# A change to a kernel

A Trainium2 kernel in raw Bass. Each change is traced through the code before it is run; then its result is given, and at the end why.

## The inputs

From the reference program:

~~~python
kernel_name = 'mk_flamingo_gated_d4_seqx_r8_9f570c'
~~~

The reference program's inputs, by name, type and shape:

~~~text
x: float32 [4, 512, 128]
ctx_1024: float32 [4, 154, 128]
mask_BxS2_bf1: bool [4, 154]
g_xattn: float32 [4]
g_ffn: float32 [4]
L0_xattn_Wq: float32 [128, 128]
L0_xattn_Wk: float32 [128, 128]
L0_xattn_Wv: float32 [128, 128]
L0_xattn_Wo: float32 [128, 128]
L0_xattn_q_norm_w: float32 [8]
L0_xattn_k_norm_w: float32 [8]
L0_ffn_gate_w: float32 [128, 8]
L0_ffn_gate_b: float32 [8]
L0_ffn_w1: float32 [8, 128, 512]
L0_ffn_b1: float32 [8, 512]
L0_ffn_w2: float32 [8, 512, 128]
L0_ffn_b2: float32 [8, 128]
L1_xattn_Wq: float32 [128, 1024]
L1_xattn_bq: float32 [1024]
L1_xattn_Wk: float32 [128, 1024]
L1_xattn_bk: float32 [1024]
L1_xattn_Wv: float32 [128, 1024]
L1_xattn_bv: float32 [1024]
L1_xattn_Wo: float32 [1024, 128]
L1_xattn_bo: float32 [128]
L1_xattn_ln_gamma: float32 [128]
L1_xattn_ln_beta: float32 [128]
L1_ffn_gate_w: float32 [128, 8]
L1_ffn_gate_up_w: float32 [8, 128, 512]
L1_ffn_down_w: float32 [8, 256, 128]
L2_xattn_Wq: float32 [128, 128]
L2_xattn_bq: float32 [128]
L2_xattn_Wk: float32 [128, 128]
L2_xattn_bk: float32 [128]
L2_xattn_Wv: float32 [128, 128]
L2_xattn_bv: float32 [128]
L2_xattn_Wo: float32 [128, 128]
L2_xattn_bo: float32 [128]
L2_ffn_w_ln1: float32 [128]
L2_ffn_Wq: float32 [128, 1024]
L2_ffn_Wkva: float32 [128, 48]
L2_ffn_Wkvb: float32 [16, 512]
L2_ffn_Wo: float32 [1024, 128]
L2_ffn_w_ln2: float32 [128]
L2_ffn_Wgate: float32 [128, 8]
L2_ffn_expert_bias: float32 [8]
L2_ffn_Wg: float32 [8, 128, 64]
L2_ffn_Wu: float32 [8, 128, 64]
L2_ffn_Wd: float32 [8, 64, 128]
L2_ffn_sWg: float32 [1, 128, 64]
L2_ffn_sWu: float32 [1, 128, 64]
L2_ffn_sWd: float32 [1, 64, 128]
L3_xattn_wq: float32 [8, 8]
L3_xattn_bq: float32 [8]
L3_xattn_wk: float32 [8, 8]
L3_xattn_bk: float32 [8]
L3_xattn_wv: float32 [8, 8]
L3_xattn_bv: float32 [8]
L3_xattn_wo: float32 [128, 128]
L3_xattn_bo: float32 [128]
L3_ffn_gate_w: float32 [16, 128]
L3_ffn_w_gate_up: float32 [16, 128, 128]
L3_ffn_w_down: float32 [16, 64, 128]
L3_ffn_shared_w_gate: float32 [352, 128]
L3_ffn_shared_w_up: float32 [352, 128]
L3_ffn_shared_w_down: float32 [128, 352]
L3_ffn_shared_gate_w: float32 [1, 128]
~~~

## The kernel

This version passes the check below. Parts that the changes do not touch are left out, as marked.

~~~python
from contextlib import ExitStack
import concourse.bass as bass
from concourse import mybir
import numpy as np
F32 = mybir.dt.float32
BF16 = mybir.dt.bfloat16
U8 = mybir.dt.uint8
ALU = mybir.AluOpType
ACT = mybir.ActivationFunctionType
X_AXIS = mybir.AxisListType.X
P = 128
D = 128
B = 4
SEQ = 512
# ... lines 15 to 18 left out
H = 16
# ... lines 20 to 23 left out
class Core:
    def __init__(self, nc, ctx):
# ... lines 26 to 39 left out
        self.quad = self.sb("quad", [P, 4])
# ... lines 41 to 48 left out
        self.psum = ctx.enter_context(nc.psum_tensor("psum", [P, 8, 512], F32))
# ... lines 50 to 53 left out
def setup(core, io, loads):
    nc = core.nc
    with ExitStack() as scope:
# ... lines 57 to 65 left out
        with nc.Block() as block:
# ... lines 67 to 75 left out
            def _(pool):
# ... lines 77 to 91 left out
                nc.gpsimd.memset(core.quad[:], 1.0).then_inc(groups, 1)
# ... lines 93 to 100 left out
                nc.gpsimd.affine_select(out=core.quad[:], in_=core.quad[:], compare_op=ALU.is_ge, fill=0.0, base=0,
                                        pattern=[[-32, 4]], channel_multiplier=1).then_inc(groups, 1)
                pool.wait_ge(groups, 6)
                nc.gpsimd.affine_select(out=core.quad[:], in_=core.quad[:], compare_op=ALU.is_ge, fill=0.0, base=31,
                                        pattern=[[32, 4]], channel_multiplier=-1).then_inc(groups, 1)
                pool.wait_ge(groups, 7)
                nc.gpsimd.tensor_copy(core.ot[:], core.quad[:].unsqueeze(2).to_broadcast([P, 4, 8]))
# ... lines 108 to 127 left out
            def _(dve):
# ... lines 129 to 139 left out
                nc.vector.tensor_copy(core.ctxt[:, :, :, 0:CTX - P], by_batch[:, :, P:CTX].unsqueeze(2).to_broadcast([P, B, 4, CTX - P]))
                nc.vector.tensor_scalar(core.ctxp[:, :, 0:CTX], by_batch, 1.0, None, ALU.mult)
class View:
    def __init__(self, ap):
        self.ap = ap
    def __getitem__(self, key):
        return self.ap[key] if key != slice(None) else self.ap
# ... lines 147 to 157 left out
def rows_rstd(core, name, dve_sem, act_sem, rms=False):
# ... lines 159 to 174 left out
def wide_attention(core, L, w, gate, loaded, n_loads, late_loads, slots_out, slots_gate, router):
    nc, psum = core.nc, core.psum
    DK, G = 64, 2
    NG = H // G
# ... lines 179 to 181 left out
    H0, H1, OV, OUT = 4, 5, 6, 7
    scale = float(DK) ** -0.5
    s = {n: nc.alloc_semaphore(f"{L}_{n}") for n in (
        "bq", "pad", "vec", "xn", "xt_ps", "xt", "q_ps", "q", "k_ps", "k", "v_ps", "v", "sc", "mx", "ex", "rs", "nm", "nt",
        "tr", "pt", "tt_ps", "tt", "pv", "o", "op", "yr", "yvar", "ysd", "bo_ps", "bo", "rvar", "rsd", "summed")}
    back = [nc.alloc_semaphore(f"{L}_back{b}") for b in range(B)]
    with ExitStack() as scope:
# ... lines 189 to 194 left out
        vm = sb("vm", [P, 2, H * DK])
        vt = sb("vt", [P, 2, H * DK])
        negmax = sb("negmax", [P, 2, 2, G, 2])
        total = sb("total", [P, 2, G, QT])
        praw = sb("praw", [P, 3, G, QT, CTX])
        pm = sb("pm", [P, 2, G, QT, MAIN])
        pt4 = sb("pt4", [P, 2, QT, 2 * G, 32])
        pT = sb("pT", [P, 3, G, SEQ])
        tT = sb("tT", [P, SEQ])
        oT = sb("oT", [P, 2, SEQ])
        bq = sb("bqs", [P, NG])
        bo = sb("bos", [1, D])
# ... lines 207 to 215 left out
        with nc.Block() as block:
# ... lines 217 to 222 left out
            def _(pool):
# ... lines 224 to 234 left out
                for n in range(NS):
# ... lines 236 to 243 left out
                    nc.gpsimd.tensor_tensor(pm[:, n % 2].rearrange("p j t k -> p (j t) k"),
                                            praw[:, n % 3, :, :, 0:MAIN].rearrange("p j t k -> p (j t) k"),
                                            inv.unsqueeze(2).to_broadcast([P, G * QT, MAIN]), ALU.mult).then_inc(s["nm"], 1)
                    if n >= 4:
                        pool.wait_ge(s["tt_ps"], n // 2 - 1)
                    i0 = G * (n % 2)
                    for j in range(G):
                        ins = nc.gpsimd.tensor_tensor(pt4[:, n // 2 % 2, :, i0 + j, 0:TAIL], praw[:, n % 3, j, :, MAIN:CTX],
                                                      total[:, n % 2, j, :].unsqueeze(2).to_broadcast([P, QT, TAIL]), ALU.mult)
                    ins.then_inc(s["nt"], 1)
            @block.tensor
            def _(pe):
# ... lines 256 to 264 left out
                def keys(b, i, bank):
                    g0, g1 = key_unit(i)
                    for g in range(g0, g1):
                        last = nc.tensor.matmul(psum[:, bank, (g - g0) * CTX:(g - g0 + 1) * CTX], w["wk"][:, g * P:(g + 1) * P],
                                                core.ctxT[:, b * CTX:(b + 1) * CTX], start=True, stop=True)
                    last.then_inc(s["k_ps"], 1)
                def value(b, i, bank):
                    rows = core.ctxT[:, b * CTX:b * CTX + MAIN] if i < 2 else core.ctxt[:, b].rearrange("p j k -> p (j k)")
                    nc.tensor.matmul(psum[:, bank, :], rows, w["wv"][:, (i % 2) * 512:(i % 2 + 1) * 512], start=True, stop=True).then_inc(s["v_ps"], 1)
                def scores(n, u):
                    b, g = n // NG, n % NG
                    if u == 0:
                        pe.wait_ge(s["q"], n + 1)
                        pe.wait_ge(s["k"], 3 * b + g // 3 + 1)
                    if n:
                        pe.wait_ge(s["ex"], G * QT * (n - 1) + QT * u + QT)
                    for x in range(2):
                        t = 2 * u + x
                        for j in range(G):
                            rows = slice(DK * j, DK * j + DK)
                            last = nc.tensor.matmul(psum[:, 2 * u + j, x * CTX:(x + 1) * CTX], qT[rows, g, t * P:(t + 1) * P], kT[rows, g, :],
                                                    start=True, stop=True)
                    last.then_inc(s["sc"], 1)
                def turned(m):
                    pe.wait_ge(s["nm"], m + 1)
                    if m:
                        pe.wait_ge(s["pt"], 2 * m)
                    for j in range(G):
                        for t in range(QT):
                            last = nc.tensor.transpose(psum[:, H0 + j, t * P:(t + 1) * P], pm[:, m % 2, j, t, :], core.ident[:])
                        last.then_inc(s["tr"], 1)
                def tails(m):
                    pe.wait_ge(s["nt"], m + 1)
                    pe.wait_ge(s["pt"], 2 * m + 2)
                    for t in range(QT):
                        last = nc.tensor.transpose(psum[:, H1, t * P:(t + 1) * P], pt4[:, m // 2 % 2, t].rearrange("p i k -> p (i k)"), core.ident[:])
                    last.then_inc(s["tt_ps"], 1)
                def values(m):
                    b, g = m // NG, m % NG
                    pe.wait_ge(s["pt"], 2 * m + 2)
                    pe.wait_ge(s["tt"], m // 2 + 1)
                    if g == 0:
                        pe.wait_ge(s["v"], 4 * (b + 1))
                    if m:
                        pe.wait_ge(s["o"], m)
# ... lines 310 to 320 stand in the diff
                    if g == 0 and b:
                        pe.wait_ge(s["yr"], b)
                    for t in range(QT):
                        last = nc.tensor.matmul(psum[:, OUT, t * P:(t + 1) * P], oT[:, m % 2, t * P:(t + 1) * P], w["wo"][:, g * P:(g + 1) * P],
                                                start=(g == 0 and t == 0), stop=False, skip_group_check=True)
                    if g == NG - 1:
                        if b == 0:
                            pe.wait_ge(s["bo"], 1)
                        for t in range(QT):
                            last = nc.tensor.matmul(psum[:, OUT, t * P:(t + 1) * P], core.ones[0:1, :], bo[0:1, :],
                                                    start=False, stop=True, skip_group_check=True)
                    last.then_inc(s["op"], 1)
                pe.wait_ge(loaded, 16 * n_loads)
                for i in range(3):
# ... lines 335 to 352 stand in the diff
                        scores(n, 0)
                    if 0 <= n - 2 < NS:
                        m = n - 2
                        if n - 1 + NG < NS:
                            pe.wait_ge(s["q"], n + NG)
                        if g == 2:
                            pe.wait_ge(s["v"], min(4 * (b + 1), 4 * B))
                        if n < NS:
                            if g == 1 and b:
                                pe.wait_ge(s["v"], 4 * b + 3)
                            if g == 3 and b + 1 < B:
                                pe.wait_ge(s["k"], 3 * (b + 1) + 1)
                            if g == 5 and b + 1 < B:
                                pe.wait_ge(s["v"], 4 * (b + 1) + 1)
                            if g == 6 and b + 1 < B:
                                pe.wait_ge(s["k"], 3 * (b + 1) + 2)
                            if g == 7 and b + 1 < B:
                                pe.wait_ge(s["v"], 4 * (b + 1) + 2)
                            if g == 0:
                                pe.wait_ge(s["k"], 3 * (b + 1))
                        if m >= 2:
                            pe.wait_ge(s["tt"], m // 2)
                        if b == B - 1 and g == 3:
                            pe.wait_ge(router.s["xt"], 1)
                        if b == B - 1 and g == 5:
                            pe.wait_ge(router.s["lg"], 1)
                        turned(m)
                    if n < NS:
                        scores(n, 1)
                    if 0 <= n - 4 < NS:
                        values(n - 4)
                    if n < NS:
                        if b + 1 < B:
                            if n >= 2:
                                pe.wait_ge(s["pt"], 2 * (n - 2) + 1)
                            if n == 1:
                                pe.wait_ge(s["q"], NG + 1)
                            if g == 0:
                                rowsT(b + 1, H0)
                            query(n + NG, H0)
                        elif g in (2, 4):
                            pe.wait_ge(s["pt"], 2 * (n - 2) + 1)
                            if g == 2:
                                router.rowsT(pe, 0, xn[:, 1], H0)
                            else:
                                router.logits(pe, 0, router.xnT, H0)
                    if n >= 3 and n % 2 and n - 2 < NS:
                        tails(n - 2)
                    if n < NS:
                        if n >= 2:
# ... lines 403 to 412 stand in the diff
                    if 0 <= n - 5 < NS:
                        output(n - 5)
            @block.scalar
            def _(act):
                act.wait_ge(loaded, 16 * n_loads)
                nc.scalar.activation(bq[:], w["bq"][:], ACT.Copy, scale=scale).then_inc(s["bq"], 1)
                def rows_root(b):
                    act.wait_ge(s["rvar"], b + 1)
                    own = core.std[:, b * QT:(b + 1) * QT]
                    nc.scalar.activation(own, own, ACT.Sqrt).then_inc(s["rsd"], 1)
                def rowsT(b, bank):
                    act.wait_ge(s["xt_ps"], b + 1)
                    if b:
                        act.wait_ge(s["q_ps"], b * NG)
                    nc.scalar.activation(xnT[:], psum[:, bank, :], ACT.Copy).then_inc(s["xt"], 1)
                def query(m, bank):
                    act.wait_ge(s["q_ps"], m + 1)
                    nc.scalar.activation(qT[:, m % NG, :], psum[:, bank, :], ACT.Identity, scale=scale, bias=bq[:, m % NG:m % NG + 1]).then_inc(s["q"], 1)
                def keys(b, i, bank):
                    g0, g1 = key_unit(i)
                    act.wait_ge(s["k_ps"], 3 * b + i + 1)
                    for g in range(g0, g1):
                        ins = nc.scalar.activation(kT[:, g, :], psum[:, bank, (g - g0) * CTX:(g - g0 + 1) * CTX], ACT.Identity, bias=w["bk"][:, g:g + 1])
                    ins.then_inc(s["k"], 1)
                def exps(n, u):
                    act.wait_ge(s["mx"], 2 * n + u + 1)
                    if u == 0:
                        if n >= 3:
                            act.wait_ge(s["nt"], n - 2)
                        if n >= 2:
                            act.wait_ge(s["nt"], n - 1)
                    for j in range(G):
                        for x in range(2):
                            t = 2 * u + x
                            nc.scalar.activation(praw[:, n % 3, j, t, :], psum[:, 2 * u + j, x * CTX:(x + 1) * CTX], ACT.Exp,
                                                 bias=negmax[:, n % 2, u, j, x:x + 1], accum_out=total[:, n % 2, j, t:t + 1]).then_inc(s["ex"], 1)
                def values(m):
                    act.wait_ge(s["pv"], m + 1)
                    if m >= 2:
                        act.wait_ge(s["op"], m - 1)
                    nc.scalar.activation(oT[:, m % 2, :], psum[:, OV, :], ACT.Copy).then_inc(s["o"], 1)
                def root(b):
                    act.wait_ge(s["yvar"], b + 1)
                    nc.scalar.activation(sdv[:], sdv[:], ACT.Sqrt).then_inc(s["ysd"], 1)
# ... lines 457 to 460 left out
                rowsT(0, OUT)
# ... lines 462 to 470 left out
                        values(n - 4)
                    if n < NS and b + 1 < B:
                        if g == 0:
                            rowsT(b + 1, H0)
                        query(n + NG, H0)
                        if g in (2, 5, 7):
                            keys(b + 1, (2, 5, 7).index(g), H1)
                    if b == B - 1 and g == 2:
                        router.rows_out(act, 0, router.xnT[:], H0)
                    if n == 6:
                        rows_root(2)
                    if g == 6 and b:
                        if b == 1:
                            rows_root(3)
                        root(b - 1)
                        if b == B - 2:
                            router.spread_root(act)
                root(B - 1)
            @block.vector
            def _(dve):
                v = Steps(dve, s["vec"], 0, 0)
                def summed(b):
                    dve.wait_ge(back[b], 16 * 2 * QT)
                    pairs = results[b].rearrange("p (k d) -> p k d", d=D)
                    wt = core.slot_wt[:, b * QT:(b + 1) * QT, :].rearrange("p t r -> p (t r)")
                    v.step(nc.vector.tensor_tensor(pairs, pairs, wt.unsqueeze(2).to_broadcast([P, 2 * QT, D]), ALU.mult))
                    v.done()
                    halves = results[b].rearrange("p (t r d) -> p t r d", r=2, d=D)
                    nc.vector.tensor_tensor(y[:], halves[:, :, 0, :], halves[:, :, 1, :], ALU.add).then_inc(s["summed"], 1)
                    dve.wait_ge(s["summed"], b + 1)
                    update_rows(core, v, b, y[:].rearrange("p t d -> p (t d)"), slots_gate, y, parts, mv)
                    nc.vector.tensor_scalar(core.std[:, b * QT:(b + 1) * QT], core.stat[:, b * QT:(b + 1) * QT, 1], LN_EPS, None, ALU.add).then_inc(s["rvar"], 1)
                def normed(b):
                    dve.wait_ge(s["rsd"], b + 1)
                    v.step(nc.vector.reciprocal(core.rstd[:, b * QT:(b + 1) * QT], core.std[:, b * QT:(b + 1) * QT]))
                    v.done()
                    if b >= 3:
                        dve.wait_ge(s["yr"], b - 2)
                    for t in range(QT):
                        n = b * QT + t
                        ins = nc.vector.tensor_scalar(xn[:, b % 3, t, :], core.resid[:, n, :], core.stat[:, n, 0:1], core.rstd[:, n:n + 1],
                                                      ALU.subtract, ALU.mult)
                    ins.then_inc(s["xn"], 1)
                def value(b, i, bank):
# ... lines 515 to 521 stand in the diff
                    dve.wait_ge(s["sc"], 2 * n + u + 1)
                    nc.vector.tensor_reduce(negmax[:, n % 2, u].rearrange("p j x -> p (j x)").rearrange("p (j x) -> p j x", x=2),
                                            psum[:, 2 * u:2 * u + 2, 0:2 * CTX].rearrange("p j (x k) -> p j x k", x=2),
                                            X_AXIS, ALU.max, negate=True).then_inc(s["mx"], 1)
                def inverted(n):
                    dve.wait_ge(s["ex"], G * QT * (n + 1))
                    nc.vector.reciprocal(total[:, n % 2].rearrange("p j t -> p (j t)"), total[:, n % 2].rearrange("p j t -> p (j t)")).then_inc(s["rs"], 1)
                def turned(m):
                    if m >= 3:
                        dve.wait_ge(s["pv"], m - 2)
                    for j in range(G):
                        dve.wait_ge(s["tr"], 2 * m + j + 1)
                        nc.vector.tensor_copy(pT[:, m % 3, j, :], psum[:, H0 + j, :]).then_inc(s["pt"], 1)
                def tails(m):
                    dve.wait_ge(s["tt_ps"], m // 2 + 1)
                    nc.vector.tensor_copy(tT[:], psum[:, H1, :]).then_inc(s["tt"], 1)
                def finished(b, part):
                    if part == 0:
                        dve.wait_ge(s["op"], NG * (b + 1))
                        nc.vector.tensor_tensor(y[:], psum[:, OUT, :].rearrange("p (t d) -> p t d", d=D), xn[:, b % 3], ALU.add).then_inc(s["yr"], 1)
                        dve.wait_ge(s["yr"], b + 1)
                        for t in range(QT):
                            v.step(nc.vector.bn_stats(parts[:, t, :], y[:, t, :]))
                        v.done()
                        for t in range(QT):
                            v.step(nc.vector.bn_aggr(mv[:, t, :], parts[:, t, :]))
                        v.done()
                        nc.vector.tensor_scalar(sdv[:], mv[:, :, 1], LN_EPS, None, ALU.add).then_inc(s["yvar"], 1)
                    if part == 1:
                        dve.wait_ge(s["ysd"], b + 1)
                        v.step(nc.vector.reciprocal(sdv[:], sdv[:]))
                        v.done()
                        for t in range(QT):
                            v.step(nc.vector.tensor_scalar(y[:, t, :], y[:, t, :], mv[:, t, 0:1], sdv[:, t:t + 1], ALU.subtract, ALU.mult))
                        v.done()
                        v.step(nc.vector.tensor_tensor(y[:], y[:], w["gamma"][:].unsqueeze(1).to_broadcast([P, QT, D]), ALU.mult))
                        v.done()
                        v.step(nc.vector.tensor_tensor(y[:], y[:], w["beta"][:].unsqueeze(1).to_broadcast([P, QT, D]), ALU.add))
                        v.done()
                    if part == 2:
                        add_rows(core, v, b, y[:].rearrange("p t d -> p (t d)"), gate, y)
# ... lines 563 to 574 stand in the diff
                        maxima(n, 0)
                    if 0 <= n - 1 < NS:
                        inverted(n - 1)
                    if 0 <= n - 2 < NS:
                        turned(n - 2)
                    if n < NS:
                        maxima(n, 1)
# ... lines 582 to 590 stand in the diff
                        if b == B - 2:
                            router.spread(dve, v)
                    if n == 2:
                        summed(2)
                    if n == 7:
                        normed(2)
                    if n == 11:
                        summed(3)
                    if n == 15:
                        normed(3)
                    if b and g == 7 and b < B:
                        finished(b - 1, 1)
                    if b >= 2 and g == 0:
                        finished(b - 2, 2)
                    if b == B - 1 and g == 1:
                        dve.wait_ge(s["xt_ps"], 2)
                        router.front_first(dve, v, xn[:, 1])
                    if b == B - 1 and g in (4, 5):
                        router.best(dve, v, 0, g - 4, H0)
                finished(B - 1, 0)
                finished(B - 1, 1)
                finished(B - 1, 2)
def add_rows(core, v, b, src, gate, new, base=None):
    rb = core.resid[:, bass.ds(b * QT, QT), :].rearrange("p t d -> p (t d)") if base is None else base
    v.step(core.nc.vector.scalar_tensor_tensor(out=new[:].rearrange("p t d -> p (t d)"), in0=src,
                                               scalar=1.0 if gate is None else core.gate[:, gate:gate + 1],
                                               in1=rb, op0=ALU.mult, op1=ALU.add))
    v.done()
def keep_rows(core, v, b, new, parts, mv, dest=None):
    nc = core.nc
    rb = (dest or core.resid)[:, bass.ds(b * QT, QT), :].rearrange("p t d -> p (t d)")
    for t in range(QT):
        v.step(nc.vector.bn_stats(parts[:, t, :], new[:, t, :]))
    v.done()
    v.step(nc.vector.tensor_scalar(rb, new[:].rearrange("p t d -> p (t d)"), 1.0, None, ALU.mult))
    for t in range(QT):
        v.step(nc.vector.bn_aggr(mv[:, t, :], parts[:, t, :]))
    v.done()
    v.step(nc.vector.tensor_scalar(core.stat[:, bass.ds(b * QT, QT), :], mv[:], 1.0, None, ALU.mult))
    v.done()
def update_rows(core, v, b, src, gate, new, parts, mv):
    add_rows(core, v, b, src, gate, new)
    keep_rows(core, v, b, new, parts, mv)
NK = 5
# ... lines 635 to 638 left out
def narrow_attention(core, L, w, gate, kind, loaded, n_loads, late_loads=(), router=None, dispatch=None):
    nc, psum = core.nc, core.psum
    rope, masked, plain = kind == "rope", kind == "mask", kind == "plain"
    DK, NG, QB = 8, 4, 3
# ... lines 643 to 645 left out
    LANES, OUT, SUMS = 2, 6, 7
    scale = 128.0 ** -0.5 if plain else float(DK) ** -0.5
    s = {n: nc.alloc_semaphore(f"{L}_{n}") for n in (
        "prep", "k_zero", "q_ones", "vz_zero", "bvb", "made", "stats", "sd", "vec", "xn", "xt_ps", "xt", "q_ps", "rms_s", "rms_v",
        "q_raw", "k_raw", "v_ps", "vz", "vt", "q_f", "k_f", "qt_ps", "kt_ps", "qc", "kc", "pen_ps", "pen",
        "bias_ps", "bias", "biased", "sc", "mx", "mt_ps", "mrow", "s2", "pt", "pv", "ov", "on", "out", "added")}
# ... lines 652 to 655 left out
    with ExitStack() as scope:
# ... lines 657 to 665 left out
        vt = sb("vt", [P, B, NG, NG, DK])
        negmax = sb("negmax", [P, 2, 2, NG, 2 * QT])
        mrow = sb("mrow", [2 * NG, 2, SEQ])
        pT = sb("pT", [P, 2 * NG, SEQ])
# ... lines 670 to 714 left out
        with nc.Block() as block:
            @block.sync
            def _(sp):
# ... lines 718 to 721 left out
                def queries_in(f):
# ... lines 723 to 729 left out
                    if f >= QB:
                        sp.dma_start(q4[9:128:32, f % QB, :, :], core.ones[0:1, 0:64].unsqueeze(1).to_broadcast([1, 128, 64])).then_inc(q_in[f], 16)
# ... lines 732 to 742 left out
                sp.dma_start(k4[9:128:32, :, :, :], core.ones[0:1, 0:80].unsqueeze(1).to_broadcast([1, 128, 80])).then_inc(pen_in, 16)
# ... lines 744 to 768 left out
            def _(pool):
                pool.wait_ge(loaded, 16 * n_loads)
                if plain:
                    hm = core.hmask[:].rearrange("p (c j) -> p c j", c=NG).unsqueeze(3).to_broadcast([P, NG, NG, DK])
                    for dst, src in ((wkp[:].rearrange("p j d c -> p c j d"), w["wk"]), (wqp[:].rearrange("p j d c -> p c j d"), w["wq"]),
                                     (wvb[:].rearrange("p (c j) d -> p c j d", c=NG), w["wv"])):
                        nc.gpsimd.tensor_tensor(dst, src[:].unsqueeze(1).unsqueeze(1).to_broadcast([P, NG, NG, DK]), hm, ALU.mult).then_inc(s["prep"], 1)
# ... lines 776 to 785 left out
                if not rope:
                    pool.wait_ge(s["bias"], 2)
                    for b in range(B):
                        pool.wait_ge(s["xn"], b + 1)
                        rows = core.resid[:, b * QT:(b + 1) * QT, :]
                        nc.gpsimd.tensor_tensor(rows, rows, gbo[:].unsqueeze(1).to_broadcast([P, QT, D]), ALU.add).then_inc(s["biased"], 1)
            @block.tensor
            def _(pe):
# ... lines 794 to 821 left out
                def keysT(f, bank):
                    pe.wait_ge(s["k_f"], (2 if masked else 4) * (f + 1))
                    pe.wait_ge(s["vt"], f + 1)
# ... lines 825 to 832 left out
                def first_scores(m):
# ... lines 834 to 838 left out
                    if m == 1:
                        pe.wait_ge(s["vt"], B)
# ... lines 841 to 847 left out
                    for k in range(count):
                        c, t = 2 * half + (off + k) // QT, (off + k) % QT
                        for j in range(NG):
                            rows = slice(32 * j, 32 * j + 32)
# ... lines 852 to 856 left out
                def scores(f, i0, i1):
                    if f >= B:
                        return
                    for i in range(i0, i1):
# ... lines 861 to 877 left out
                        for k in range(count):
                            c, t = 2 * half + (off + k) // QT, (off + k) % QT
                            for j in (2 * h, 2 * h + 1):
                                rows = slice(32 * j, 32 * j + 32)
# ... lines 882 to 884 left out
                def max_rows(p):
                    pe.wait_ge(s["mx"], UNITS // 2 * (p + 1))
                    cols = negmax[:, p // 2 % 2, p % 2].rearrange("p j e -> p (j e)").rearrange("p (x t) -> p t x", t=QT)
                    for t in range(QT):
                        last = nc.tensor.transpose(psum[0:2 * NG, 0, t * P:(t + 1) * P], cols[:, t, :], core.ident[:])
                    last.then_inc(s["mt_ps"], 1)
                def scoresT(b, c):
# ... lines 892 to 896 left out
                    for x in (range(c, c + 1) if c < NG else range(NG)):
                        for j in range(NG):
                            rows = slice(32 * j, 32 * j + 32)
# ... lines 900 to 908 left out
                def products(b, c):
# ... lines 910 to 913 left out
                    if c == 0:
                        pe.wait_ge(s["vz"], b + 1)
                        pe.wait_ge(s["vt"], b + 1)
# ... lines 917 to 920 left out
                    for j in range(NG):
                        x = c * P + 32 * j
                        nc.tensor.matmul(psum[32 * j:32 * j + 32, OUT, :], vz[:, b, x:x + 32] if c < NG else vt[:, b, j].rearrange("p c d -> p (c d)"),
                                         pT[:, (n % 2) * NG + j, :], start=(c == 0), stop=(c == NG))
                def sums(b, c):
# ... lines 926 to 930 left out
                    for j in range(NG):
                        last = nc.tensor.matmul(psum[32 * j:32 * j + 32, SUMS, :], core.oz[:, c, :] if c < NG else core.ot[:].rearrange("p c d -> p (c d)"),
                                                pT[:, (n % 2) * NG + j, :], start=(c == 0), stop=(c == NG))
                    last.then_inc(s["pv"], 1)
                def output(b):
# ... lines 936 to 942 left out
                    for t in range(QT):
                        pe.wait_ge(s["on"], 2 * b + t // 2 + 1)
                        last = nc.tensor.matmul(psum[:, 1, t * P:(t + 1) * P], oT[:, t * P:(t + 1) * P], w["wo"][:], start=True, stop=True)
# ... lines 946 to 973 left out
                if not rope:
                    pe.wait_ge(s["mx"], UNITS)
                    pe.wait_ge(s["bvb"], 1)
                    nc.tensor.matmul(psum[:, OUT, 0:D], bvb[:], w["wo"][:], start=True, stop=True).then_inc(s["bias_ps"], 1)
# ... lines 978 to 1044 left out
            def _(act):
                def filled(x):
                    nc.scalar.activation(q4[:, x].rearrange("p c q -> p (c q)"), core.oneb[:, 0:1].to_broadcast([P, NG * SEQ]), ACT.Copy).then_inc(s["q_ones"], 1)
# ... lines 1048 to 1085 left out
                def exps(b, c):
                    n = SLOTS * b + c
                    if n >= 2:
                        act.wait_ge(s["pv"], n - 1)
                    for j in range(NG):
                        act.wait_ge(s["s2"], NG * n + j + 1)
                        nc.scalar.activation(pT[:, (n % 2) * NG + j, :], psum[:, LANES + j, :], ACT.Exp, scale=scale).then_inc(s["pt"], 1)
                def values(b):
                    if b < 0:
                        return
                    act.wait_ge(s["pv"], SLOTS * (b + 1))
                    if b:
                        act.wait_ge(s["on"], 2 * b)
                    nc.scalar.activation(ov[:], psum[:, OUT, :], ACT.Copy).then_inc(s["ov"], 1)
# ... lines 1100 to 1103 left out
                nc.scalar.activation(vz[:].rearrange("p f e -> p (f e)"), core.oneb[:, 0:1].to_broadcast([P, B * NG * WIDE]), ACT.Copy,
# ... lines 1105 to 1168 left out
            def _(dve):
# ... lines 1170 to 1180 left out
                def contexts(f):
# ... lines 1182 to 1185 left out
                    elif masked:
                        if f:
                            dve.wait_ge(s["k_f"], 2 * f)
                        v.step(nc.vector.tensor_tensor(kraw[:], bank[0:KH, 0:2 * D].rearrange("p (x e) -> p x e", x=2),
                                                       w["bk"][0:KH, :].unsqueeze(1).to_broadcast([KH, 2, D]), ALU.add))
                        v.done()
                        for x in range(2):
                            nc.vector.tensor_tensor(kf[:, f, x].rearrange("p h d -> p (h d)").rearrange("p (j d c) -> p c j d", j=NG, c=NG),
                                                    kraw[:, x].rearrange("p (c j d) -> p c j d", j=NG, c=NG),
                                                    m_f[:, f, x:x + 1].unsqueeze(2).unsqueeze(3).to_broadcast([KH, NG, NG, DK]), ALU.mult).then_inc(s["k_f"], 1)
# ... lines 1196 to 1201 left out
                    nc.vector.tensor_tensor(vt[:, f], bank[:, 384:512].rearrange("p (c j d) -> p j c d", c=NG, j=NG),
                                            core.quad[:].unsqueeze(1).unsqueeze(3).to_broadcast([P, NG, NG, DK]), ALU.mult).then_inc(s["vt"], 1)
# ... lines 1204 to 1226 left out
                def rotated(x, rows, nt, root, cs, sn, wn, done):
# ... lines 1228 to 1232 left out
                    v.step(nc.vector.tensor_tensor(tmp, x, root.unsqueeze(2).to_broadcast(full), ALU.mult))
                    v.done()
                    v.step(nc.vector.tensor_tensor(x, tmp, wn[0:rows, :].unsqueeze(1).to_broadcast(full), ALU.mult))
# ... lines 1236 to 1238 left out
                    bv = tmpb.rearrange("p (t h) d -> p t h d", h=H)
                    shape = [rows, nt, H, DK // 2]
                    cb = cs[0:rows, :, :].unsqueeze(2).to_broadcast(shape)
                    sbn = sn[0:rows, :, :].unsqueeze(2).to_broadcast(shape)
                    lo, hi = slice(0, DK // 2), slice(DK // 2, DK)
                    v.step(nc.vector.tensor_tensor(av[:, :, :, lo], xv[:, :, :, lo], cb, ALU.mult))
                    v.step(nc.vector.tensor_tensor(av[:, :, :, hi], xv[:, :, :, hi], cb, ALU.mult))
                    v.step(nc.vector.tensor_tensor(bv[:, :, :, lo], xv[:, :, :, hi], sbn, ALU.mult))
                    v.step(nc.vector.tensor_tensor(bv[:, :, :, hi], xv[:, :, :, lo], sbn, ALU.mult))
                    v.done()
                    xg = x.rearrange("p (t h) d -> p t (h d)", h=H).rearrange("p t (j d c) -> p t c j d", j=NG, c=NG)
                    ag, bg = (y.rearrange("p t (c j) d -> p t c j d", c=NG) for y in (av, bv))
# ... lines 1251 to 1278 left out
                def normalised(b):
# ... lines 1280 to 1286 left out
                    for x in range(2):
                        cols = slice(x * 256, (x + 1) * 256)
                        nc.vector.tensor_tensor(oT[:, cols], ov[:, cols], rsum[:, cols], ALU.mult).then_inc(s["on"], 1)
# ... lines 1290 to 1309 left out
                if masked:
# ... lines 1311 to 1314 left out
                    v.step(nc.vector.tensor_tensor(pen[:], pen[:], w["pad"][:].unsqueeze(1).to_broadcast([KH, B, 2]), ALU.add))
                    v.done()
                    nc.vector.tensor_copy(pen_w[:], pen[:].rearrange("p b c -> p c b").unsqueeze(2).to_broadcast([KH, 2, H, B])).then_inc(s["made"], 1)
# ... lines 1318 to 1331 left out
                if not rope:
                    dve.wait_ge(s["bias_ps"], 1)
                    nc.vector.tensor_tensor(gbo[:], psum[:, OUT, 0:D], w["bo"][:], ALU.add).then_inc(s["bias"], 1)
# ... lines 1335 to 1377 left out
class Router:
    def __init__(self, core, scope, L, w, E, loaded, n_loads, extra=None, x1=None):
        self.core, self.nc, self.w, self.E = core, core.nc, w, E
# ... lines 1381 to 1404 left out
        core, s = self.core, self.s
# ... lines 1406 to 1423 left out
        nc, core, at0 = self.nc, self.core, 0 if rstd is self.rstd0 else f * QT
# ... lines 1425 to 1448 left out
    def best(self, dve, v, f, r, bank):
        nc, s, E, NL = self.nc, self.s, self.E, self.NL
        le = self.lg[:, :, 0:E]
        revb = self.rev[:].unsqueeze(1).to_broadcast([P, QT, E])
        def across(x):
            return x.unsqueeze(2).to_broadcast([P, QT, E])
        if r == 0:
# ... lines 1456 to 1458 left out
            if "gate_b" in self.w:
                nc.vector.tensor_tensor(self.lg[:], src, self.w["gate_b"][:].unsqueeze(1).to_broadcast([P, QT, E]), ALU.add).then_inc(s["lg"], 1)
# ... lines 1461 to 1484 left out
def experts(router, L, w, gate, items, loaded, n_loads):
    core, E, extra, x1 = router.core, router.E, router.extra, router.x1
    nc, psum = core.nc, core.psum
# ... lines 1488 to 1506 left out
    with ExitStack() as scope:
# ... lines 1508 to 1521 left out
        with nc.Block() as block:
# ... lines 1523 to 1595 left out
            def _(dve):
# ... lines 1597 to 1601 left out
                def across(x):
                    return x.unsqueeze(2).to_broadcast([P, QT, E])
# ... lines 1604 to 1661 left out
class Dispatch:
    GROUPS = ((0, 8), (8, 12), (12, 16))
    def __init__(self, core, scope, L, w, loaded, n_loads, capacity, slots_in, zeroed):
        self.core, self.nc, self.w = core, core.nc, w
# ... lines 1666 to 1678 left out
        self.before = sb("before", [P, 3, E], BF16)
# ... lines 1680 to 1685 left out
        self.rows = sb("rows", [P, QT, D])
# ... lines 1687 to 1707 left out
        core = self.core
# ... lines 1709 to 1731 left out
    def logits_in(self, dve, k, lg, bank):
# ... lines 1733 to 1735 left out
        self.nc.vector.tensor_tensor(lg, self.core.psum[:, bank, 0:n * E].rearrange("p (t e) -> p t e", e=E),
                                     self.w["gate_b"][:].unsqueeze(1).to_broadcast([P, n, E]), ALU.add).then_inc(self.s["lg"], 1)
    def best(self, dve, v, k, lg, tmp):
# ... lines 1739 to 1743 left out
        revb = self.rev[:].unsqueeze(1).to_broadcast([P, n, E])
        def across(x):
            return x.unsqueeze(2).to_broadcast([P, n, E])
# ... lines 1747 to 1786 left out
    def place(self, dve, v, k, tmp, bank):
# ... lines 1788 to 1795 left out
        v.step(nc.vector.tensor_tensor(slot, ranks, self.first[:].unsqueeze(1).to_broadcast([P, n, E]), ALU.add))
# ... lines 1797 to 1831 left out
def sparse_experts(dispatch, L, w, loaded, n_loads, b2, slots_out):
    core, capacity, slots_in = dispatch.core, dispatch.capacity, dispatch.slots_in
    nc, psum = core.nc, core.psum
# ... lines 1835 to 1845 left out
    with ExitStack() as scope:
# ... lines 1847 to 1858 left out
        with nc.Block() as block:
# ... lines 1860 to 1932 left out
            def _(dve):
# ... lines 1934 to 1950 left out
                for e in range(E + 1):
# ... lines 1952 to 1956 left out
                    if e:
# ... lines 1958 to 1961 left out
                        nc.vector.tensor_tensor(ys[:, e - 1, 0:m0, :], bank[:, 0:m0, :],
                                                b2b[:, e - 1, :].unsqueeze(1).to_broadcast([P, m0, D]), ALU.add)
                        nc.vector.tensor_tensor(ys[0:nt, e - 1, mt, :], bank[0:nt, mt, :], b2b[0:nt, e - 1, :], ALU.add).then_inc(s["y"], 1)
def causal_attention(core, L, w, x1, loaded, n_loads, router):
    nc, psum = core.nc, core.psum
    DK, NOPE, ROPE, R = 64, 32, 32, 16
    KEY = ROPE + R
    NG, NQUAD, HB = 8, 4, 4
# ... lines 1970 to 1981 left out
    s = {n: nc.alloc_semaphore(f"{L}_{n}") for n in (
        "var", "sd", "vec", "gvec", "rv", "rms", "const", "wqn", "wt_ps", "wt", "wa_ps", "wp", "wo_ps", "wvo", "xr", "fp", "fr", "krot",
        "qd", "qp", "sc", "mx", "ex", "rs", "nm", "tr", "pt", "pv", "o", "out", "yr")}
# ... lines 1985 to 1990 left out
    with ExitStack() as scope:
# ... lines 1992 to 2009 left out
        pT = sb("pT", [P, 2, 10, HB, P])
# ... lines 2011 to 2019 left out
        def turn_queries(on, v, tmp, t):
            x = qpad[:, t, :, 0:ROPE]
            x0, x1_ = x[:, :, 0::2], x[:, :, 1::2]
            cos = w["cos"][:, t, :].unsqueeze(1).to_broadcast([P, H, ROPE // 2])
            sin = w["sin"][:, t, :].unsqueeze(1).to_broadcast([P, H, ROPE // 2])
# ... lines 2025 to 2045 left out
        with nc.Block() as block:
            @block.gpsimd
            def _(pool):
# ... lines 2049 to 2062 left out
                for n in range(N):
# ... lines 2064 to 2067 left out
                    if u == 4:
                        x = mine.rearrange("p (a k) -> p a k", a=4)
                        ins = nc.gpsimd.tensor_tensor(x, x, inv.unsqueeze(2).to_broadcast([P, 4, 2 * P]), ALU.mult)
                    elif u % 2 == 0:
                        x = mine.rearrange("p (a k) -> p a k", a=2)
                        ins = nc.gpsimd.tensor_tensor(x, x, inv[:, 0:2].unsqueeze(2).to_broadcast([P, 2, SEQ]), ALU.mult)
                    else:
                        x = mine.rearrange("p (a k) -> p a k", a=2)
                        nc.gpsimd.tensor_tensor(x[:, :, 0:3 * P], x[:, :, 0:3 * P], inv[:, 0:2].unsqueeze(2).to_broadcast([P, 2, 3 * P]), ALU.mult)
                        ins = nc.gpsimd.tensor_tensor(x[:, :, 3 * P:], x[:, :, 3 * P:], inv[:, 2:4].unsqueeze(2).to_broadcast([P, 2, P]), ALU.mult)
# ... lines 2078 to 2080 left out
                    if f < B and f:
                        if x == 1:
                            pool.wait_ge(s["fr"], count(k) + 1)
                            pool.wait_ge(s["qp"], QT * (f - 1) + 1)
                            if f >= 2:
                                pool.wait_ge(s["pv"], NQUAD * (f - 1))
# ... lines 2087 to 2093 left out
            def _(pe):
# ... lines 2095 to 2130 left out
                def scores(i):
# ... lines 2132 to 2137 left out
                    if u == 4:
                        for a in range(2):
                            for j in range(2):
                                rows = slice(DK * j, DK * j + DK)
                                nc.tensor.matmul(psum[:, bank + j, 2 * P * a:2 * P * a + 2 * P], qT[rows, 2 * c + a, P:2 * P], kT[rows, b % 2, 0:2 * P],
                                                 start=(a == 0), stop=True, skip_group_check=True)
                        for j in range(2):
                            diag = psum[:, bank + j, :].rearrange("p (a k) -> p a k", a=2)[:, :, P:2 * P]
                            last = nc.tensor.matmul(diag, core.identb[:], future[:], start=False, stop=True, skip_group_check=True)
                    elif u % 2 == 0:
                        g = 2 * c + u // 2
                        for j in range(2):
                            rows = slice(DK * j, DK * j + DK)
                            nc.tensor.matmul(psum[:, bank + j, :], qT[rows, g, 3 * P:SEQ], kT[rows, b % 2, :], start=True, stop=True)
                        for j in range(2):
                            last = nc.tensor.matmul(psum[:, bank + j, 3 * P:SEQ], core.identb[:], future[:, 0, :], start=False, stop=True,
                                                    skip_group_check=True)
                    else:
                        g = 2 * c + u // 2
                        for j in range(2):
                            rows = slice(DK * j, DK * j + DK)
                            nc.tensor.matmul(psum[:, bank + j, 0:3 * P], qT[rows, g, 2 * P:3 * P], kT[rows, b % 2, 0:3 * P], start=True, stop=True)
                        for j in range(2):
                            rows = slice(DK * j, DK * j + DK)
                            nc.tensor.matmul(psum[:, bank + j, 3 * P:SEQ], qT[rows, g, 0:P], kT[rows, b % 2, 0:P], start=False, stop=True,
                                             skip_group_check=True)
                        for j in range(2):
                            last = nc.tensor.matmul(psum[:, bank + j, 2 * P:SEQ], core.identb[:], future[:].rearrange("p a k -> p (a k)"),
                                                    start=False, stop=True, skip_group_check=True)
# ... lines 2167 to 2176 left out
                def values(q):
# ... lines 2178 to 2183 left out
                    for k in range(QT):
                        at0 = SPOT[k] + k if k < 3 else SPOT[3]
                        for j in range(HB):
                            last = nc.tensor.matmul(psum[32 * j:32 * j + 32, VAL, k * P:SEQ], kpad[:, b % 2, k, 0, ROPE:DK],
                                                    pT[:, q % 2, at0:at0 + QT - k, j, :], start=(k == 0), stop=(k == QT - 1), skip_group_check=True)
                    last.then_inc(s["pv"], 1)
                def output(b):
                    pe.wait_ge(s["o"], NQUAD * (b + 1))
                    for c in range(NQUAD):
                        for t in range(QT):
                            last = nc.tensor.matmul(psum[:, VAL, t * P:(t + 1) * P], oT[:, c, t * P:(t + 1) * P], wvo[:, c, :],
                                                    start=(c == 0 and t == 0), stop=(c == NQUAD - 1), skip_group_check=True)
# ... lines 2196 to 2205 left out
                for c in range(NQUAD):
                    for j in range(HB):
                        rows = slice(32 * j, 32 * j + 32)
                        last = nc.tensor.matmul(psum[:, 2 + j, c * R:(c + 1) * R], wqnT[rows, c, :], wkT[rows, c, 0:R], start=True, stop=True)
                last.then_inc(s["wa_ps"], 1)
                for c in range(NQUAD):
                    for j in range(HB):
                        rows = slice(32 * j, 32 * j + 32)
                        last = nc.tensor.matmul(psum[rows, 6, c * P:(c + 1) * P], wkT[rows, c, :], w["wo"][rows, c, :], start=True, stop=True)
# ... lines 2215 to 2238 left out
            def _(act):
# ... lines 2240 to 2298 left out
                def values(q):
                    act.wait_ge(s["pv"], q + 1)
# ... lines 2301 to 2318 left out
            def _(dve):
# ... lines 2320 to 2357 left out
                def turned(m):
# ... lines 2359 to 2361 left out
                    if q >= 2 and u == 0:
                        dve.wait_ge(s["pv"], q - 1)
                    src = psum[:, TURN:TURN + 2, :]
                    if u == 4:
                        for j in range(2):
                            ins = nc.vector.tensor_copy(pT[:, q % 2, 1:5:3, j::2, :],
                                                        src[:, j, :].rearrange("p (a k x) -> p k a x", a=2, k=2))
                    else:
                        t = 3 if u % 2 == 0 else 2
                        heads = slice(u // 2 * 2, u // 2 * 2 + 2)
                        nc.vector.tensor_copy(pT[:, q % 2, t:t + 7:3, heads, :],
                                              src[:, :, 0:3 * P].rearrange("p j (k x) -> p k j x", x=P))
                        ins = nc.vector.tensor_copy(pT[:, q % 2, 7 if t == 3 else 0, heads, :], src[:, :, 3 * P:SEQ])
# ... lines 2375 to 2428 left out
def build(nc, io):
    with ExitStack() as ctx:
        core = Core(nc, ctx)
# ... lines 2432 to 2457 left out
        regrouped(L, w, sem, "wo", D, io["L0_xattn_Wo"])
# ... lines 2459 to 2474 left out
        core.arena = core.sb("expert_arena", [P, 2 * 8 * 512])
        core.arena_used = 0
# ... lines 2477 to 2485 left out
        loads.append((slots_in[0:CAPACITY * 8, :].rearrange("(t p) d -> p t d", p=P), core.zero[:].unsqueeze(1).to_broadcast([P, CAPACITY * 8 // P, D]),
# ... lines 2487 to 2491 left out
        core.projections = core.sb("projections", [P, 4, H * 64])
# ... lines 2493 to 2495 left out
        w["wo"] = View(core.projections[:, 3, :].rearrange("p (c d) -> p c d", d=D))
        load(L, w, sem, "wo", [P, 8, D], io["L1_xattn_Wo"].rearrange("(c p) d -> p c d", p=P))
        w["wo"] = w["wo"][:].rearrange("p c d -> p (c d)")
        for n in ("q", "k"):
            load(L, w, sem, "b" + n, [P, 8], io[f"L1_xattn_b{n}"])
        load(L, w, sem, "bv", [P, 8], io["L1_xattn_bv"].rearrange("(g p) -> p g", p=P))
        load(L, w, sem, "bo", [1, D], row(io["L1_xattn_bo"]))
# ... lines 2503 to 2512 left out
        core.spare = w["gu"], w["dn"]
        items = [([(w["gu"][:, e, c * P:(c + 1) * P], w["gu"][:, e, 256 + c * P:256 + (c + 1) * P], P) for c in range(2)],
                  [(e, [(c, slice(0, P), w["dn"][:, e, c, :]) for c in range(2)])]) for e in range(8)]
# ... lines 2516 to 2522 left out
        regrouped(L, w, sem, "wo", D, io["L2_xattn_Wo"])
# ... lines 2524 to 2526 left out
        load(L, w, sem, "bo", [P, D], io["L2_xattn_bo"].partition_broadcast(P))
# ... lines 2528 to 2540 left out
        load(L, w, sem, "wo", [P, 4, D], io["L2_ffn_Wo"])
# ... lines 2542 to 2556 left out
        lo, hi = slice(0, 64), slice(64, 128)
# ... lines 2558 to 2570 left out
        regrouped(L, w, sem, "wo", D, io["L3_xattn_wo"])
# ... lines 2572 to 2574 left out
        load(L, w, sem, "bo", [P, D], io["L3_xattn_bo"].partition_broadcast(P))
# ... lines 2576 to 2593 left out
        items.append(([(w["swg"][:, k * P:k * P + m], w["swu"][:, k * P:k * P + m], m) for k, m in enumerate(widths)],
                      [(16, [(k, slice(0, m), w["swd"][0:m, k, :]) for k, m in enumerate(widths)])]))
# ... lines 2596 to 2598 left out
        setup(core, io, [x for x in loads if x[3] == 0])
# ... lines 2600 to 2607 left out
def kernel(**inputs):
# ... lines 2609 to 2622 left out
    for n in ("Wq", "Wk", "Wv", "Wo", "bv", "bo", "ln_gamma", "ln_beta"):
# ... lines 2624 to 2630 left out
    for n in ("bq", "bk", "bv", "bo"):
# ... lines 2632 to 2643 left out
    for n in ("bq", "bk", "bv"):
# ... lines 2645 to 2668 left out
~~~

## The check

Each version is built for the chip and then run in the instruction-level simulator with its race detector on. The run must end, and the outputs must be finite and agree with the reference within bounds. A version can fail by a data race, a semaphore race, a deadlock, NaN or inf, wrong values, a read of memory that it has not written, or a refusal by the build. The simulator fills memory that was never written with NaN and refuses most reads of bytes that still belong to an earlier tile. The race detector takes semaphore waits and drains, with what follows from them, as order. Queue order serves between TensorE's matmuls and transposes, except in the row-tile case below; on another engine it does not order a compute instruction's write after an earlier compute instruction's read, whatever the distance. It also counts as data races, when nothing orders them, two engines on one PSUM bank and 32-partition quadrant, reads included; two matmuls from different row tiles of one tiling mode into one bank and quadrant; and two Pool instructions in which different Q7 cores both read or both write the same 16 partitions, the cores being counted from each operand's start partition. A wait on an engine's compute instruction covers its earlier compute instructions. Most reads of SBUF or PSUM bytes last written under another tensor's name are refused, padding included.

## Change 1, to the kernel above

~~~diff
--- before.py
+++ after.py
@@ -310,11 +310,7 @@
                     for j in range(G):
                         h = G * g + j
                         nc.tensor.matmul(psum[DK * j:DK * j + DK, OV, :], vm[:, b % 2, h * DK:(h + 1) * DK], pT[:, m % 3, j, :], start=True, stop=False)
-                    for j in range(G):
-                        h = G * g + j
-                        rows = slice(32 * (h % 4), 32 * (h % 4) + 32)
-                        last = nc.tensor.matmul(psum[DK * j:DK * j + DK, OV, :], vt[rows, b % 2, h * DK:(h + 1) * DK], tT[rows, :], start=False, stop=True)
-                    last.then_inc(s["pv"], 1)
+                    nc.tensor.matmul(psum[:, OV, :], vt[:, b % 2, g * P:(g + 1) * P], tT[:], start=False, stop=True, skip_group_check=True).then_inc(s["pv"], 1)
                 def output(m):
                     b, g = m // NG, m % NG
                     pe.wait_ge(s["o"], m + 1)
@@ -335,18 +331,23 @@
                     keys(0, i, i)
                 for i in range(4):
                     value(0, i, 3 + i)
+                for g in range(NG):
+                    last = nc.tensor.matmul(psum[0:1, OUT, 0:D], w["bv"][:, g:g + 1], w["wo"][:, g * P:(g + 1) * P], start=(g == 0), stop=(g == NG - 1))
+                last.then_inc(s["bo_ps"], 1)
+                for i in range(4):
+                    if i < 3:
+                        pe.wait_ge(s["k"], i + 1)
+                    else:
+                        pe.wait_ge(s["v"], 1)
+                    value(1, i, i)
+                pe.wait_ge(s["bo"], 1)
                 rowsT(0, OUT)
                 for g in range(NG):
-                    if g < 3:
-                        pe.wait_ge(s["k"], g + 1)
+                    if g < 4:
+                        pe.wait_ge(s["v"], 5 + g)
                     elif g < 7:
                         pe.wait_ge(s["v"], g - 2)
                     query(g, g)
-                pe.wait_ge(s["q"], NG)
-                for g in range(NG):
-                    last = nc.tensor.matmul(psum[0:1, OUT, 0:D], w["bv"][:, g:g + 1], w["wo"][:, g * P:(g + 1) * P], start=(g == 0), stop=(g == NG - 1))
-                last.then_inc(s["bo_ps"], 1)
-                pe.wait_ge(s["bo"], 1)
                 for n in range(NS + 5):
                     b, g = n // NG, n % NG
                     if n < NS:
@@ -403,10 +404,10 @@
                             pe.wait_ge(s["pt"], 2 * (n - 2) + 2)
                         if n >= 3 and n % 2:
                             pe.wait_ge(s["tt"], (n - 1) // 2)
-                        if b and g in (0, 1):
+                        if b >= 2 and g in (0, 1):
                             value(b, 2 + g, H1)
                         if b + 1 < B:
-                            if g in (4, 6):
+                            if b and g in (4, 6):
                                 value(b + 1, g // 2 - 2, H1)
                             if g in (2, 5, 7):
                                 keys(b + 1, (2, 5, 7).index(g), H1)
@@ -515,7 +516,13 @@
                     dve.wait_ge(s["v_ps"], 4 * b + i + 1)
                     if b >= 2 and i == 0:
                         dve.wait_ge(s["pv"], NG * (b - 1))
-                    nc.vector.tensor_copy((vm if i < 2 else vt)[:, b % 2, (i % 2) * 512:(i % 2 + 1) * 512], psum[:, bank, :]).then_inc(s["v"], 1)
+                    cols = slice((i % 2) * 512, (i % 2 + 1) * 512)
+                    if i < 2:
+                        nc.vector.tensor_copy(vm[:, b % 2, cols], psum[:, bank, :]).then_inc(s["v"], 1)
+                    else:
+                        nc.vector.tensor_tensor(vt[:, b % 2, cols].rearrange("p (x c e) -> p x c e", x=2, c=4),
+                                                psum[:, bank, :].rearrange("p (x c e) -> p x c e", x=2, c=4),
+                                                core.quad[:].unsqueeze(1).unsqueeze(3).to_broadcast([P, 2, 4, DK]), ALU.mult).then_inc(s["v"], 1)
                 def maxima(n, u):
                     if n >= 2 and u == 0:
                         dve.wait_ge(s["ex"], G * QT * (n - 1))
@@ -563,12 +570,14 @@
                         keep_rows(core, v, b, y, parts, mv)
                 for i in range(4):
                     value(0, i, 3 + i)
+                dve.wait_ge(s["bo_ps"], 1)
+                nc.vector.tensor_tensor(bo[:], psum[0:1, OUT, 0:D], w["bo"][:], ALU.add).then_inc(s["bo"], 1)
+                for i in range(4):
+                    value(1, i, i)
                 summed(0)
                 normed(0)
                 summed(1)
                 normed(1)
-                dve.wait_ge(s["bo_ps"], 1)
-                nc.vector.tensor_tensor(bo[:], psum[0:1, OUT, 0:D], w["bo"][:], ALU.add).then_inc(s["bo"], 1)
                 for n in range(NS + 5):
                     b, g = n // NG, n % NG
                     if n < NS:
@@ -582,9 +591,9 @@
                     if n >= 3 and n % 2 and n - 2 < NS:
                         tails(n - 2)
                     if n < NS:
-                        if b and g in (0, 1):
+                        if b >= 2 and g in (0, 1):
                             value(b, 2 + g, H1)
-                        if b + 1 < B and g in (4, 6):
+                        if b and b + 1 < B and g in (4, 6):
                             value(b + 1, g // 2 - 2, H1)
                     if b and g == 5:
                         finished(b - 1, 0)
~~~

### Trace

1. The diff, in its order.
 - PE `values`: four 32-row matmuls from `vt`, `tT` into bank OV=6 become one 128-row, 128-column matmul; `pv` is kept.
 - PE prologue: the `bo_ps` chain moves before `rowsT(0, OUT)`, four `value(1, i, i)` go to banks 0-3, `bo` is awaited earlier, query waits change, `pe.wait_ge(s["q"], NG)` goes.
 - PE loop: in-loop values for b=1 go.
 - DVE `value`: the `vt` half is multiplied by `core.quad`.
 - DVE prologue and loop: the bias add and `value(1, i, i)` come earlier; in-loop values match the PE's.

2. Does the full-height product give the same sum? The old row tile was `32 * (h % 4)`. For columns `g * P:(g + 1) * P` the heads are 2g and 2g+1. `pt4` places head j at `i0 + j`, with `i0 = G * (n % 2)`; for g=3 that is i=2,3, equal to 6%4 and 7%4. In `vt` the half is viewed as (x=2, c=4, e=64), so head 8*(i%2)+4x+c has h%4=c. `core.quad` is built by two selects: p-32c>=0 and 31-p+32c>=0, so column c is one only on quadrant c. The other quadrants of `vt` are zero and the neighbour heads in `tT` drop out. The sum holds.

3. Do the accumulation bits hold in bank 6? The j=0 matmul with `start=True` covers partitions 0-63, and j=1 covers 64-127. By the Trainium skill's PSUM page, `first_mm` clears only the written quadrants, so neither clears the other's bits. The 128-partition matmul then finds all bits set and accumulates. All these matmuls have contraction 128, so no two row tiles meet. This closes.

4. Is the DVE multiply legal? Output `[P, 2, 4, 64]`, one PSUM input of 512 fp32, and one SBUF input broadcast to three free dims. There is only one PSUM tensor input and both inputs start at partition 0. `core.quad` is written in `setup`, whose block comes before this one, and the narrow attention reads it in the same shape. The operand is sound.

5. Value counts. The prologue gives value(0,0..3) as v_ps 1-4 and value(1,0..3) as 5-8; DVE waits for `4 * b + i + 1`, so 5-8 for b=1. In the loop, b=1 with g=4,6 gives value(2,0), value(2,1), and b=2 with g=0,1 gives value(2,2), value(2,3). b=2 with g=4,6 and b=3 with g=0,1 complete batch 3. PE and DVE use the same conditions. Slot b%2=1 has no earlier reader when batch 1 is written. No count is lost or doubled.

6. Banks for `value(1, i, i)`. Banks 0-2 held `keys(0, i, i)`; PE waits `k` >= 1, 2, 3. Bank 3 held value(0,0), and PE waits `v` >= 1. The bias chain uses bank 7, which no value uses; `pe.wait_ge(s["bo"], 1)` then precedes `rowsT(0, OUT)` in the same bank. Each old reader is ordered before its new writer.

7. Does an early wait make a cycle? PE now needs `k` before `rowsT(0)`, and DVE does value(1) before `summed(0)`. ACT must therefore run `keys(0, ...)` without first needing `rvar` or `xt_ps`. The ACT lines just before `rowsT(0, OUT)` are left out, so their order cannot be settled; no cycle is visible in the printed lines.

8. Prologue queries. `query(g, g)` with g=0..3 waits `v` >= 5..8, which frees banks 0-3 from value(1,g). For g=4..6, `v` >= 2..4 frees value(0,1..3), and it is already implied. Query 7 writes bank 7 after the transposed rows; the wait for `xt` would be in PE lines left out, and that placement is untouched.

9. What did the removed `pe.wait_ge(s["q"], NG)` hold? After `query(7, 7)` the queue now enters the loop directly. At n=0, `scores(0, 0)` runs `pe.wait_ge(s["q"], n + 1)`, which is q >= 1, and `pe.wait_ge(s["k"], 3 * b + g // 3 + 1)`, which is k >= 1. `if n:` skips the `ex` wait. It then writes `psum[:, 2 * u + j, ...]`: bank 0 for j=0 and bank 1 for j=1.

10. Who still reads bank 1? ACT's `query(m, bank)` reads `psum[:, bank, :]` for m=1 and then increments `q` to 2. With q >= 1 only the read of bank 0 has finished. Could another wait cover the ACT read of bank 1? The last printed PE waits before this are `v` >= 8 and lower, `bo` >= 1 and `k` >= 3. `v` and `bo` come from DVE, and `k` from the ACT keys of batch 0, which PE met before it even issued the queries. None comes after ACT's query(1).

11. The next block is wider still. At n=0 neither `turned` nor `values` runs, so `scores(0, 1)` follows. Its u=1 skips the q wait and n=0 skips the `ex` wait. It writes banks 2 and 3, while ACT's query(2) and query(3) reads, counted as q=3 and q=4, are ordered by nothing. `rowsT(1, H0)` then writes bank 4, whose query(4) read lost the `q` >= 8 wait too; whether a wait in the left-out `rowsT` lines covers it is not seen. In the old code q >= 8 closed all of these.

12. Could the order of completion help? PE order says nothing about ACT. By the Trainium skill's PSUM page, a TensorE write and a ScalarE read of one bank and quadrant at once are a collision, and a write before the read also destroys the query product. Later trips are safe: scores(1, 0) waits for `ex`, which comes from ACT after all eight prologue queries.

13. Weighing. The masked tail product, the value counts and the early bias all hold. ACT's hidden prologue order leaves a small deadlock doubt. The lost `q` >= 8 wait leaves banks 1-3 written by n=0 scores with no order against ACT's query reads, on every schedule. The race detector should report this first, as a PSUM data race.

Verdict before the run: it fails with a data race (chance of passing: 4 in 100).

### Result

The version failed with a data race.

~~~text
PsumBankConflict: PSUM bank conflict (core 0): Activation READ(psum) and the earlier PE WRITE(psum) both use PSUM bank 1, partitions 0-31, and nothing orders them: the earlier instruction is PE instruction #964 and engine Activation is only synchronized with PE instructions through #954.
Prior Instruction I-3256 :  PE Matmult out=[dt.float32@psum_set+666:[[4096, 128], [1, 154]]] in=[dt.float32@L1x_kT_set+78848:[[1232, 64], [1, 154]], dt.float32@L1x_qT_set+262272:[[4096, 64], [1, 128]]] start_tensor_calc=True stop_tensor_calc=True tile_size=(64, 128) tile_position=(64, 0)  update:S[L1x_sc]++1
Current Instruction I-4699 : ACT Activation wait:S[L1x_q_ps]>=2 out=[dt.float32@L1x_qT_set+512:[[4096, 128], [1, 512]]] in=[dt.float32@psum_set+512:[[4096, 128], [1, 512]], dt.float32@L1x_bqs_set+1:[[8, 128], [1, 1]], 0.125, 0] func=ActivationFunctionType.Identity  update:S[L1x_q]++1
~~~

## Trying a fix

Step 10 found this. PE #964 is the last matmul of `scores(0, 0)`, j=1, x=1 (offset 666 = 512 + 154, update `sc`). The ACT read waiting for `q_ps` >= 2 is `query(1)` on bank 1. PE needs `q` >= NG before its loop, which also covers step 11's banks 2 to 4.

~~~diff
--- before.py
+++ after.py
@@ -349,4 +349,5 @@
                         pe.wait_ge(s["v"], g - 2)
                     query(g, g)
+                pe.wait_ge(s["q"], NG)
                 for n in range(NS + 5):
                     b, g = n // NG, n % NG
~~~

With `q` at 8, all eight ACT query reads precede the loop's first writes to banks 0 to 7. The wait adds no cycle: ACT's prologue queries need only `xt` and `q_ps`, both supplied earlier by PE. The failing run already reached `query(1)`, so the early `value(1, i, i)` and bias did not deadlock. A later fault in the masked product or loop counts remains possible, but their recount holds. Chance of passing: 92 in 100.

The patched version stopped with an error in the simulator.

~~~text
RuntimeError: Attempt to read from psum tensor psum but that data is in the middle of an accumulation group. 
~~~

### A second try, on top of the first

The run shows that the first cause was right: the bank conflict is gone, and a second fault that it hid now shows. The message names no bank. In `values(m)` the two `vm` matmuls open groups in bank OV, on partitions 0-63 and 64-127, with `stop=False`. The change put the only `stop=True` on a 128-partition matmul with `skip_group_check=True`, where each half used to get an unskipped `stop=True` of its own. That skipped matmul evidently does not close both groups, so ACT's read after `pv` likely meets an open one. A repair can close them under the check. The causal `scores` show the form: unskipped matmuls with `start=True, stop=True`, then skipped ones with `start=False` that add. OUT and the causal `values` skip throughout; the first form leaves less to assume.

~~~diff
--- before.py
+++ after.py
@@ -310,5 +310,5 @@
                     for j in range(G):
                         h = G * g + j
-                        nc.tensor.matmul(psum[DK * j:DK * j + DK, OV, :], vm[:, b % 2, h * DK:(h + 1) * DK], pT[:, m % 3, j, :], start=True, stop=False)
+                        nc.tensor.matmul(psum[DK * j:DK * j + DK, OV, :], vm[:, b % 2, h * DK:(h + 1) * DK], pT[:, m % 3, j, :], start=True, stop=True)
                     nc.tensor.matmul(psum[:, OV, :], vt[:, b % 2, g * P:(g + 1) * P], tT[:], start=False, stop=True, skip_group_check=True).then_inc(s["pv"], 1)
                 def output(m):
~~~

Each `vm` group now closes itself, and the skipped 128-partition matmul still adds, because the Trainium skill's PSUM page gives `last_mm` no effect on the written-bits. `pv` stays on that last matmul, so no count moves. The printed causal `scores` pass with this form, even where one skipped matmul spans two earlier regions. What remains is the tail product itself: tail padding or an ordering slip further on. Chance of passing: 88 in 100.

The patched version passed the check.

The run confirms both hunks together; the patched version was not run on a chip. The `q` wait cures the race and restores only the old order, giving up the direct entry from `query(7, 7)` into the loop. The `stop=True` hunk closes the groups for the simulator and leaves the sums alone; no run tested it alone.

"both supplied earlier by PE" is false: ACT increments `xt`. That those queries need nothing else rests on left-out lines of the ACT prologue. "unskipped matmuls" fails for `u == 4`, whose first matmuls skip too. "OUT and the causal `values` skip throughout" fails for OUT: the `bo_ps` chain writes that bank without the flag. The early bias and value order and the masked product stay.

## Why change 1 failed

The first deciding rule is the check's: two engines on one PSUM bank and quadrant need an order. Before the change, `pe.wait_ge(s["q"], NG)` gave it, standing between the prologue queries and the loop.

The second rule is the simulator's: PSUM data may not be read while its own accumulation group is open under the group check. Before the change, each half of bank OV ended its own group with an unskipped `stop=True`. With the groups closed by the `vm` matmuls, the patched version passed.

A chip would be harmed by the race. The Trainium skill's PSUM page says a TensorE write and a ScalarE read of one bank and quadrant at once raise an error and corrupt the read. Scores written first would also replace the query product. The open group is a matter of marking: by the same page `last_mm` has no observable effect.

The trace in hindsight. The forecast was right about the race. Steps 9 and 10 decided it, with the very bank and ACT read of the message.

Step 1 is false: "four 32-row matmuls". `for j in range(G)` with G=2 issues two.

Step 3 is right about the bits, but "This closes" does not hold: it never asked whether the simulator regards both groups as ended. The second run stopped there, after the race was cured.

Step 4 is false: "reads it in the same shape". The narrow attention broadcasts `core.quad` to `[P, NG, NG, DK]`, which is [P, 4, 4, 8]; the new operand is [P, 2, 4, 64].

Step 11's bank 4 claim rests on PE `rowsT` lines left out. Step 12 relies on unprinted ACT prologue order, as do steps 7 and 8 on left-out lines. The patched version keeps the early bias and value order, so step 7's deadlock doubt is settled.

To carry over. When prologue work is reordered and a wait for a full count is dropped, take the first loop trip, where guards such as `if n:` skip waits, and check for each PSUM bank written that a remaining wait covers the other engine's last read of it. When several matmuls that end accumulation groups are merged into one, check also that each group opened before is still closed by the time its bytes are read.
